# A change to a kernel

A Trainium2 kernel in Tile for eight cores. Each change is traced through the code before it is run; then its result is given, and at the end why.

## The inputs

From the reference program:

~~~python
kernel_name = 'mk_conv_seq_d1_conv_nchw1024_735131'
_drawn_inputs = setup_float32
def setup_float32(seed: int = 0):
    np.random.seed(seed)
    _w = jnp.asarray
    def _rec_inputs():
        import jax
        import jax.numpy as jnp
        _gk = jax.random.key(0)
        x = -0.0003929 + 0.9999 * jax.random.normal(jax.random.fold_in(_gk, 1), (16, 1024, 32, 32), jnp.float32)
        return x
    x = _rec_inputs()
    def _L0_conv_setup():
        import jax, jax.numpy as jnp
        import numpy as np
        import math
        B, CIN, CP, H, W = (16, 1024, 512, 32, 32)
        ORDER = 2
        GAMMA = 0.0001
        EPS = 1e-05
        def _rbf_kernel(t, p, g):
            b, c, h, w = t.shape
            n = c * h * w
            tf = t.reshape(b, n)
            pf = p.reshape(b, n)
            gf = g.reshape(b, n)
            beta = math.exp(-2.0 * GAMMA)
            alphas = [math.sqrt((2.0 * GAMMA) ** o / math.factorial(o) * beta) for o in range(ORDER + 1)]
            t_taylor = jnp.stack([jnp.float32(a) * tf ** o for o, a in enumerate(alphas)], axis=1)
            p_taylor = jnp.stack([jnp.float32(a) * pf ** o for o, a in enumerate(alphas)], axis=1)
            att = jnp.einsum('bkn,bn->bk', p_taylor, gf)
            out = jnp.einsum('bk,bkn->bn', att, t_taylor)
            return out.reshape(b, c, h, w)
        key = jax.random.key(0)
        k = jax.random.split(key, 5)
        x = jax.random.normal(k[0], (B, CIN, H, W), dtype=jnp.float32)
        s_in = 1.0 / math.sqrt(CIN)
        s_p = 1.0 / math.sqrt(CP)
        Wt = jax.random.normal(k[1], (CP, CIN), dtype=jnp.float32) * s_in
        Wp = jax.random.normal(k[2], (CP, CIN), dtype=jnp.float32) * s_in
        Wg = jax.random.normal(k[3], (CP, CIN), dtype=jnp.float32) * s_in
        Wz = jax.random.normal(k[4], (CIN, CP), dtype=jnp.float32) * s_p
        gn_w = jnp.ones((CIN,), dtype=jnp.float32)
        gn_b = jnp.zeros((CIN,), dtype=jnp.float32)
        return {'x': x, 'Wt': Wt, 'Wp': Wp, 'Wg': Wg, 'Wz': Wz, 'gn_w': gn_w, 'gn_b': gn_b}
    _L0_conv_all = _L0_conv_setup()
    _L0_conv_in = {k: v for k, v in _L0_conv_all.items() if k in ('Wt', 'Wp', 'Wg', 'Wz', 'gn_w', 'gn_b', )}
    del _L0_conv_all
    return {
        "x": x,
        "L0_conv_Wt": _L0_conv_in["Wt"],
        "L0_conv_Wp": _L0_conv_in["Wp"],
        "L0_conv_Wg": _L0_conv_in["Wg"],
        "L0_conv_Wz": _L0_conv_in["Wz"],
        "L0_conv_gn_w": _L0_conv_in["gn_w"],
        "L0_conv_gn_b": _L0_conv_in["gn_b"],
    }
def setup_float32(seed=0):
    import zlib
    import numpy as np
    out = dict(_drawn_inputs(seed))
    spreads = {'L0_conv_gn_w': (1.0, 0.2), 'L0_conv_gn_b': (0.0, 0.1)}
    factors = {'L0_conv_Wt': 8.0, 'L0_conv_Wp': 8.0}
    for name, (base, spread) in spreads.items():
        noise = np.random.default_rng([zlib.crc32(name.encode()), seed]).standard_normal(out[name].shape)
        drawn = base * np.exp(spread * noise) if base else spread * noise
        out[name] = jnp.asarray(drawn.astype(out[name].dtype))
    for name, factor in factors.items():
        out[name] = (out[name] * factor).astype(out[name].dtype)
    return out
def setup_inputs():
    return {k: jnp.asarray(v).astype(jnp.bfloat16) for k, v in setup_float32(0).items()}
~~~

## The kernel

This version passes the check below.

~~~python
import math
import numpy as np
import concourse.bass as bass
from concourse import mybir
from concourse.libnrt import PhysicalAddress, get_dma_mask_from_physical
from concourse.masks import make_identity
from concourse.replica_groups import logical_to_physical_core_id
BF = mybir.dt.bfloat16
F32 = mybir.dt.float32
ALU = mybir.AluOpType
ACTF = mybir.ActivationFunctionType
ET = mybir.EngineType
GAMMA = 0.0001
EPS = 1e-05
BETA = math.exp(-2.0 * GAMMA)
ALPHA2 = [((2.0 * GAMMA) ** o) / math.factorial(o) * BETA for o in range(3)]
NW = 8
PX = 256
KC = 8
IB = 4
JB = 8
NSLOT = 3
TOTAL = 1024.0 * 1024.0
CLASSES = [(1,), (2, 4), (6, 5), (3,), (7,)]
NCLS = len(CLASSES)
FIRST = [(n, i) for n in "pgt" for i in range(IB)]
ORDER = [(n, i) for h in (0, 2) for n in "pg" for i in (h, h + 1)] + [("t", i) for i in range(IB)]
def input_shard_spec():
    chip = ("core_a", "core_b", "hbm")
    return {
        "x": ("core_a", None, ("core_b", "hbm"), None),
        "L0_conv_Wg": (None, chip),
        "L0_conv_Wt": (None, chip),
        "L0_conv_Wz": (chip, None),
    }
def _route(arm):
    rank = arm.logical % 8
    parity = arm.pa.node_id & 1
    dst = logical_to_physical_core_id(arm.logical - rank, parity, trn_type="TRN2")
    mask = get_dma_mask_from_physical(arm.pa.phys, dst)
    return rank, PhysicalAddress.from_phys(dst), mask
def kernel(tc, ins, outs):
    nc = tc.nc
    x, out = ins["x"], outs[0]
    xv = x.rearrange("b (k p) h w -> b p k (h w)", p=128)
    ov = out.rearrange("b (j p) h w -> b p j (h w)", p=128)
    wp, wg, wt, wz = (ins["L0_conv_W" + c] for c in "pgtz")
    groups = [list(range(8))]
    tab = np.zeros((8, 8, 128), np.float32)
    for a in range(8):
        tab[a, (a // 4) * 4:(a // 4) * 4 + 4] = 1.0
    masks = nc.inline_tensor(tab, name="quad_masks")
    att_scale = np.array([[ALPHA2[0], ALPHA2[1], ALPHA2[2]] * 3], np.float32)
    z_scale = np.array([[128.0 / TOTAL, 128.0 / TOTAL, 1.0 / TOTAL]], np.float32)
    scales = nc.inline_tensor(np.concatenate([att_scale, z_scale], axis=1), name="stat_scales")
    from contextlib import ExitStack
    with ExitStack() as es:
        const = es.enter_context(tc.sbuf_pool(name="const", bufs=1))
        nat = es.enter_context(tc.sbuf_pool(name="nat", bufs=1))
        work = es.enter_context(tc.sbuf_pool(name="work", bufs=2))
        small = es.enter_context(tc.sbuf_pool(name="small", bufs=3))
        ps = es.enter_context(tc.psum_pool(name="ps", bufs=7))
        pss = es.enter_context(tc.psum_pool(name="pss", bufs=1))
        ident = const.tile([128, 128], BF, name="ident")
        warm = const.tile([128, 512], BF, name="warm")
        nc.vector.memset(warm[:], 0.0)
        make_identity(nc, ident[:])
        ones = const.tile([128, 1], F32, name="ones")
        nc.vector.memset(ones[:], 1.0)
        xs = [const.tile([128, KC, PX], BF, name=f"x{w}") for w in range(NW)]
        wTp = const.tile([128, IB, KC, 128], BF, name="wTp")
        wTx = {n: const.tile([128, KC, 512], BF, name=f"wT_{n}") for n in "gt"}
        wzx = const.tile([128, JB, 257], F32, name="wzT")
        wzb = wzx[:].bitcast(BF)
        natp = nat.tile([128, IB, 1024], BF, name="nat_p")
        natx = {n: nat.tile([128, IB, 128], BF, name=f"nat_{n}") for n in "gtz"}
        part = {n: nat.tile([128, 512], BF, name=f"part_{n}") for n in "gt"}
        part["z"] = nat.tile([128, 257], F32, name="part_z")
        gnw = const.tile([128, JB], BF, name="gnw")
        gnb = const.tile([128, JB], BF, name="gnb")
        mask = const.tile([8, 128], F32, name="mask")
        scl = const.tile([1, 12], F32, name="scl")
        rs = wzx[:, :, 256]
        grp = [2] * (NW - 1) + [3]
        attg = [const.tile([8, 3 * grp[w]], F32, name=f"attg{w}") for w in range(NW)]
        zg = [const.tile([8, 3], F32, name=f"zg{w}") for w in range(NW)]
        arow = [const.tile([1, 3 * grp[w]], F32, name=f"arow{w}") for w in range(NW)]
        zrow = [const.tile([1, 3], F32, name=f"zrow{w}") for w in range(NW)]
        recv = [const.tile([128, 7, JB * PX], BF, name=f"recv{s}") for s in range(NSLOT)]
        pview = wp.rearrange("(i p) c -> p i c", p=128)
        nc.sync.dma_start(out=natp[:, 0, :], in_=pview[:, 0, :])
        nc.sync.dma_start(out=natx["g"][:], in_=wg.rearrange("(i p) c -> p i c", p=128))
        nc.sync.dma_start(out=xs[0][:, 0:4], in_=xv[0, :, 0:4])
        nc.sync.dma_start(out=xs[0][:, 4:8], in_=xv[0, :, 4:8])
        nc.sync.dma_start(out=natp[:, 1, :], in_=pview[:, 1, :])
        nc.sync.dma_start(out=natx["t"][:], in_=wt.rearrange("(i p) c -> p i c", p=128))
        nc.sync.dma_start(out=natx["z"][:], in_=wz.rearrange("p (i c) -> p i c", c=128))
        for i in (2, 3):
            nc.sync.dma_start(out=natp[:, i, :], in_=pview[:, i, :])
        pid = nc.sync.partition_id()
        nc.sync.dma_start(out=mask[:], in_=masks[bass.ds(pid, 1)].rearrange("a r f -> (a r) f"))
        nc.sync.dma_start(out=scl[:], in_=scales[:, :])
        with nc.allow_non_contiguous_dma(reason="1024 parameters"):
            nc.sync.dma_start(out=gnw[:], in_=ins["L0_conv_gn_w"].rearrange("(j p) -> p j", p=128))
            nc.sync.dma_start(out=gnb[:], in_=ins["L0_conv_gn_b"].rearrange("(j p) -> p j", p=128))
        PARTS = [((0, JB),)] * (NW - 2) + [((0, 4), (4, 8)), ((0, 2), (2, 8))]
        shared = [t[:] for t in attg + zg + recv + [wTx["g"], wTx["t"], wzx]]
        nsem = 3 * NW + 1 + NW + 3 + NCLS * (NW + 2)
        cc = es.enter_context(tc.collective(replica_groups=groups, shared_outs=shared, sems=nsem))
        pool = iter(cc.sems)
        att_sem, z_sem, credit_sem, sent_sem = ([next(pool) for _ in range(NW)] for _ in range(4))
        own_sem = next(pool)
        gather_sem = {n: next(pool) for n in "gtz"}
        out_sem = {(w, h, c): next(pool) for w in range(NW) for h in range(len(PARTS[w])) for c in range(NCLS)}
        own = [0]
        es.enter_context(tc.manual_schedule(engines={ET.PE, ET.DVE, ET.Activation}))
        flip = [0]
        def evac(dst, src):
            flip[0] ^= 1
            if flip[0]:
                nc.vector.tensor_copy(dst, src)
            else:
                nc.scalar.copy(dst, src)
        def transpose_p(i):
            pt = ps.tile([128, KC, 128], BF, name="pt", tag="mm")
            for k in range(KC):
                nc.tensor.transpose(pt[:, k, :], natp[:, i, k * 128:(k + 1) * 128], ident[:])
            nc.vector.tensor_copy(wTp[:, i], pt[:])
        def gather(n, dst):
            pt = ps.tile([128, IB, 128], BF, name="pt", tag="mm")
            for i in range(IB):
                nc.tensor.transpose(pt[:, i, :], natx[n][:, i, :], ident[:])
            to = part[n][:, 0:256].bitcast(BF) if n == "z" else part[n][:]
            nc.scalar.copy(to, pt[:].rearrange("p i c -> p (i c)"))
            inc = cc.remote_dma_broadcast_einops(dst[:], part[n][:], remote_sem=gather_sem[n],
                                                 repeat="R p f -> S p R f", local_sem=own_sem)
            own[0] += nc.gpsimd.remote_dma_broadcast_local_sem_inc
            cc.wait_inc(gather_sem[n], inc, acquire=[dst[:]])
        def row_sums():
            junk = work.tile([128, 512], BF, name="junk", bufs=1)
            nc.scalar.activation(junk[:], natx["z"][:].rearrange("p i c -> p (i c)"), ACTF.Identity,
                                 accum_out=part["z"][:, 256:257])
        def wT(n, i, k):
            return wTp[:, i, k, :] if n == "p" else wTx[n][:, k, i * 128:(i + 1) * 128]
        st = {}
        def proj_block(n, w, i):
            single = grp[w] == 3 and n == "g" and i >= 2
            if i % 2 == 0 or single:
                st[w][n] = ps.tile([128, 1 if single else 2, PX], F32, name="pp", tag="mm")
            pt = st[w][n]
            for k in range(KC):
                nc.tensor.matmul(pt[:, 0 if single else i % 2, :], lhsT=wT(n, i, k), rhs=xs[w][:, k, :],
                                 start=(k == 0), stop=(k == KC - 1))
                if k == 3:
                    yield
        def pg_stats(w, h, pp, pg_, direct=False):
            a = st[w]["att"]
            d = pp.shape[1]
            m = work.tile([128, 2, PX], F32, name="pgm")
            m2 = work.tile([128, 2, PX], BF, name="pgm2", bufs=1)
            if direct:
                gs = work.tile([128, 512], BF, name="junk", bufs=1)
                copy, g = gs[:, 0:d * PX].rearrange("p (d f) -> p d f", f=PX), pg_
            else:
                gs = work.tile([128, 2, PX], F32, name="gs")
                copy = g = gs[:, 0:d]
            def product():
                nc.vector.scalar_tensor_tensor(out=m[:, 0:d], in0=pp, scalar=1.0, in1=g, op0=ALU.mult,
                                               op1=ALU.mult, accum_out=a[:, 3 * h + 1:3 * h + 2])
            if direct:
                product()
            nc.scalar.activation(copy, pg_, ACTF.Identity, accum_out=a[:, 3 * h:3 * h + 1])
            if not direct:
                product()
            nc.vector.scalar_tensor_tensor(out=m2[:, 0:d], in0=pp, scalar=1.0, in1=m[:, 0:d], op0=ALU.mult,
                                           op1=ALU.mult, accum_out=a[:, 3 * h + 2:3 * h + 3])
        def fold_send(stat, n, scale, gath, sem, row):
            pt = pss.tile([128, 16], F32, name="pst", tag="small")
            nc.tensor.matmul(pt[0:1, 0:n], lhsT=ones[:], rhs=stat[:], start=True, stop=True)
            scaled = nc.vector.tensor_tensor(out=row[:], in0=pt[0:1, 0:n], in1=scale, op=ALU.mult)
            inc = cc.remote_dma_broadcast_einops(gath[:], row[:], remote_sem=sem, repeat="R p f -> S (R p) f",
                                                 local_sem=own_sem)
            own[0] += nc.gpsimd.remote_dma_broadcast_local_sem_inc
            cc.wait_inc(sem, inc, acquire=[gath[:]])
            return scaled
        def att_fold(w):
            st[w]["arow"] = fold_send(st[w]["att"], 3 * grp[w], scl[:, 0:3 * grp[w]], attg[w], att_sem[w], arow[w])
        def z_fold(w):
            st[w]["row"] = fold_send(st[w]["zst"], 3, scl[:, 9:12], zg[w], z_sem[w], zrow[w])
        def att_recv(w):
            pt = pss.tile([128, 16], F32, name="pst", tag="small")
            nc.tensor.matmul(pt[:, 0:3 * grp[w]], lhsT=mask[:], rhs=attg[w][:], start=True, stop=True)
            c = small.tile([128, 3], F32, name="coef")
            nc.vector.tensor_reduce(out=c[:], in_=pt[:, 0:3 * grp[w]].rearrange("p (h c) -> p c h", c=3),
                                    op=ALU.add, axis=mybir.AxisListType.X)
            st[w]["c"] = c
            st[w]["u"] = work.tile([128, IB, PX], BF, name="u")
            st[w]["y"] = work.tile([128, IB, PX], BF, name="y")
        def make_y(w, h):
            t, u, y, c = (st[w][n] for n in ("tt", "u", "y", "c"))
            s = slice(2 * h, 2 * h + 2)
            nc.vector.tensor_scalar(out=u[:, s], in0=t[:, s], scalar1=c[:, 2:3], scalar2=c[:, 1:2],
                                    op0=ALU.mult, op1=ALU.add)
            nc.vector.tensor_tensor(out=y[:, s], in0=u[:, s], in1=t[:, s], op=ALU.mult)
        def make_bias(w):
            b = st[w]["b"] = small.tile([128, JB], F32, name="bias")
            nc.vector.tensor_scalar(out=b[:], in0=rs, scalar1=st[w]["c"][:, 0:1], scalar2=None, op0=ALU.mult)
        def z_tile(w, j):
            if j == 0:
                st[w]["z"] = work.tile([128, JB, PX], BF, name="z")
                st[w]["zs"] = small.tile([128, JB, 6], F32, name="zs")
            d = 1 if w == NW - 1 else 2
            if j % d == 0:
                st[w]["pz", j // d] = ps.tile([128, d, PX], F32, name="pz", tag="mm")
        def z_mm(w, j, blocks):
            d = 1 if w == NW - 1 else 2
            for i in blocks:
                nc.tensor.matmul(st[w]["pz", j // d][:, j % d, :], lhsT=wzb[:, j, i * 128:(i + 1) * 128],
                                 rhs=st[w]["y"][:, i, :], start=(i == 0), stop=(i == IB - 1))
        def z_out(w, j):
            d = 1 if w == NW - 1 else 2
            if j % d == d - 1:
                pt = st[w]["pz", j // d]
                for jj in range(j - d + 1, j + 1):
                    nc.vector.bn_stats(out=st[w]["zs"][:, jj, :], in_=pt[:, jj % d, :])
                nc.scalar.copy(st[w]["z"][:, j - d + 1:j + 1], pt[:])
        def z_stats(w):
            zs = st[w]["zs"]
            b = st[w]["b"]
            zst = small.tile([128, 3], F32, name="zst")
            v = zs[:].rearrange("p j (h c) -> p j h c", c=3)
            mp = small.tile([128, JB, 2], F32, name="mp")
            nc.vector.scalar_tensor_tensor(out=mp[:], in0=v[:, :, :, 1], scalar=1.0,
                                           in1=b[:].unsqueeze(2).broadcast_to([128, JB, 2]),
                                           op0=ALU.mult, op1=ALU.add, accum_out=zst[:, 0:1])
            sq = small.tile([128, JB, 2], F32, name="sq")
            nc.vector.scalar_tensor_tensor(out=sq[:], in0=mp[:], scalar=1.0, in1=mp[:],
                                           op0=ALU.mult, op1=ALU.mult, accum_out=zst[:, 1:2])
            nc.vector.tensor_reduce(out=zst[:, 2:3], in_=v[:, :, :, 2], op=ALU.add, axis=mybir.AxisListType.XY)
            st[w]["zst"] = zst
        def z_recv(w):
            pt = pss.tile([128, 16], F32, name="pst", tag="small")
            nc.tensor.matmul(pt[:, 0:3], lhsT=mask[:], rhs=zg[w][:], start=True, stop=True)
            if w == NW - 1:
                s = pt
            else:
                s = small.tile([128, 3], F32, name="zsum")
                nc.vector.tensor_copy(s[:], pt[:, 0:3])
            r = small.tile([128, 2], F32, name="rstd")
            nc.vector.tensor_scalar(out=r[:, 0:1], in0=s[:, 0:1], scalar1=s[:, 0:1], scalar2=s[:, 1:2],
                                    op0=ALU.mult, op1=ALU.subtract)
            nc.vector.scalar_tensor_tensor(out=r[:, 0:1], in0=s[:, 2:3], scalar=EPS, in1=r[:, 0:1],
                                           op0=ALU.add, op1=ALU.subtract)
            nc.scalar.activation(r[:, 0:1], r[:, 0:1], ACTF.Sqrt)
            st[w]["zsum"], st[w]["r"] = s, r
        def z_affine(w):
            s, r = st[w]["zsum"], st[w]["r"]
            B = small.tile([128, JB], F32, name="B")
            nc.vector.scalar_tensor_tensor(out=B[:], in0=st[w]["b"][:], scalar=s[:, 0:1], in1=gnw[:],
                                           op0=ALU.subtract, op1=ALU.mult)
            nc.vector.reciprocal(r[:, 1:2], r[:, 0:1])
            A = small.tile([128, JB], F32, name="A")
            nc.vector.tensor_scalar(out=A[:], in0=gnw[:], scalar1=r[:, 1:2], scalar2=None, op0=ALU.mult)
            nc.vector.scalar_tensor_tensor(out=B[:], in0=B[:], scalar=r[:, 1:2], in1=gnb[:],
                                           op0=ALU.mult, op1=ALU.add)
            st[w]["A"], st[w]["B"] = A, B
            st[w]["o"] = work.tile([128, JB, PX], BF, name="o")
        def scale(w, j, on_act):
            z, A, B = st[w]["z"], st[w]["A"], st[w]["B"]
            if on_act:
                nc.scalar.activation(z[:, j], z[:, j], ACTF.Identity, bias=B[:, j:j + 1], scale=A[:, j:j + 1])
            else:
                nc.vector.tensor_scalar(out=z[:, j], in0=z[:, j], scalar1=A[:, j:j + 1], scalar2=B[:, j:j + 1],
                                        op0=ALU.mult, op1=ALU.add)
        def add_x(w, s_, engine=nc.vector):
            engine.tensor_tensor(out=st[w]["o"][:, s_], in0=st[w]["z"][:, s_], in1=xs[w][:, s_], op=ALU.add)
        def credit(w):
            if NSLOT <= w < NW:
                st.setdefault("credit", {})[w] = cc.remote_sem_update_broadcast(
                    credit_sem[w], release=[recv[w % NSLOT][:]], local_sem=own_sem)
                own[0] += st["credit"][w].ins.local_sem_inc()
        def ship(w, late=0):
            parts = PARTS[w]
            slot, o = recv[w % NSLOT], st[w]["o"]
            cls = {r: c for c, ranks in enumerate(CLASSES) for r in ranks}
            of = o[:].rearrange("p j f -> p (j f)")
            if w >= NSLOT:
                cc.wait_inc(credit_sem[w], st["credit"][w].ins.remote_sem_inc(), block_collective=True)
            def sent(v, n):
                cc.wait_inc(sent_sem[v], n, acquire_for_writing=[st[v]["o"][:]], block_collective=True)
            for arm in tc.SwitchCoreId([ET.Pool, ET.SP], n=256):
                rank, pa, emask = _route(arm)
                if rank:
                    engines = bin(emask).count("1")
                    if w:
                        sent(w - 1, engines * len(PARTS[w - 1]))
                    for h, (j0, j1) in enumerate(parts):
                        f = slice(j0 * PX, j1 * PX)
                        cc.remote_dma(slot[:, rank - 1, f], of[:, f], remote_sem=out_sem[w, h, cls[rank]], pid=pa.pnc,
                                      routing_id=pa.rid, dma_engine_mask=emask, local_sem=sent_sem[w])
                    if w == NW - 1:
                        sent(w, engines * len(parts))
                    continue
                todo = pieces(w)
                for piece in todo[:len(todo) - late]:
                    store(arm, w, *piece)
        def pieces(w):
            own_first = [(h, c) for h in range(len(PARTS[w])) for c in (None, 0)]
            rest = [(h, c) for h in range(len(PARTS[w])) for c in range(1, NCLS)]
            if w >= NW - 2:
                return own_first[:2] + rest[:NCLS - 1] + own_first[2:] + rest[NCLS - 1:]
            return own_first + rest
        def store(arm, w, h, c, after=None):
            j0, j1 = PARTS[w][h]
            f = slice(j0 * PX, j1 * PX)
            slot = recv[w % NSLOT]
            halves = [(j, min(j + 4, j1)) for j in range(j0, j1, 4)] if j1 - j0 == JB else [(j0, j1)]
            if c is None:
                for a, b in halves:
                    nc.sync.dma_start(out=ov[w, :, a:b, 0:PX], in_=st[w]["o"][:, a:b])
                return
            total = 0
            for r in CLASSES[c]:
                src = logical_to_physical_core_id(arm.logical + r, arm.pa.node_id & 1, trn_type="TRN2")
                total += bin(get_dma_mask_from_physical(src, arm.pa.phys)).count("1")
            cc.wait_inc(out_sem[w, h, c], total, acquire=[slot[:, r - 1, f] for r in CLASSES[c]])
            for r in CLASSES[c]:
                b = (r // 4) * NW + w
                for a, e in halves:
                    dma = nc.sync.dma_start(out=ov[b, :, a:e, (r % 4) * PX:(r % 4 + 1) * PX],
                                            in_=slot[:, r - 1, a * PX:e * PX].rearrange("p (j f) -> p j f", f=PX))
                    if after is not None:
                        tc.add_manual_dep(dma.ins, after.ins.name, mybir.DependencyInfo(mybir.DependencyClass.Sync, mybir.DependencyReason.DATA))
        def ship_late(w, late, after):
            for arm in tc.SwitchCoreId([ET.Pool, ET.SP], n=256):
                if arm.logical % 8 == 0:
                    for piece in pieces(w)[-late:]:
                        store(arm, w, *piece, after=st[NW - 1][after])
        def run(hooks, k):
            for f, *args in hooks.get(k, ()):
                f(*args)
        def project(w, hooks, first=False):
            st[w] = {"att": small.tile([128, 3 * grp[w]], F32, name="att")}
            pend = {}
            for idx, (n, i) in enumerate(FIRST if first else ORDER):
                for _ in proj_block(n, w, i):
                    run(hooks, idx - 0.5)
                h = i // 2
                if n == "p":
                    pend[h] = st[w][n]
                    if grp[w] == 3 and i == 3:
                        pend[h] = work.tile([128, 2, PX], F32, name="gs")
                        nc.scalar.copy(pend[h][:], st[w][n][:])
                elif n == "g" and grp[w] == 3 and i >= 2:
                    pg_stats(w, i - 1, pend[h][:, i - 2:i - 1], st[w][n][:], direct=True)
                elif n == "g" and i % 2:
                    if grp[w] == 2:
                        pg_stats(w, h, pend[h][:], st[w][n][:])
                    else:
                        st[w]["first"] = pend[h][:], st[w][n][:]
                elif n == "t" and i % 2:
                    if h == 0:
                        st[w]["tt"] = work.tile([128, IB, PX], BF, name="t", bufs=3)
                    nc.scalar.copy(st[w]["tt"][:, i - 1:i + 1], st[w][n][:])
                run(hooks, idx)
        def zphase(w):
            ahead = 4 if w == NW - 1 else 0
            for j in range(ahead):
                z_tile(w, j)
                z_mm(w, j, range(0, 2))
            for j in range(JB):
                if j >= ahead:
                    z_tile(w, j)
                z_mm(w, j, range(2 if j < ahead else 0, IB))
                z_out(w, j)
            z_stats(w)
        def scales_pool(w, js):
            z, A, B = st[w]["z"], st[w]["A"], st[w]["B"]
            for j in js:
                nc.gpsimd.tensor_scalar(out=z[:, j], in0=z[:, j], scalar1=A[:, j:j + 1], scalar2=B[:, j:j + 1],
                                        op0=ALU.mult, op1=ALU.add)
        def first_stats(w):
            pg_stats(w, 0, *st[w]["first"])
        def scales(w, js, every):
            for j in js:
                scale(w, j, j % every != 0)
        def load_x(w):
            nc.scalar.dma_start(out=xs[w][:], in_=xv[w])
        def keep_warm(n):
            for _ in range(n):
                pt = ps.tile([128, 512], F32, name="pw", tag="mm")
                nc.tensor.matmul(pt[:], lhsT=warm[:, 0:128], rhs=warm[:], start=True, stop=True)
        keep_warm(5)
        L = slice(0, 4), slice(4, 8)
        transpose_p(0)
        gather("g", wTx["g"])
        project(0, {0: [(transpose_p, 1), (gather, "t", wTx["t"]), (row_sums,), (gather, "z", wzx)],
                    1: [(transpose_p, 2), (transpose_p, 3)], 4: [(load_x, 1)], 9: [(att_fold, 0)],
                    10: [(load_x, 2)]}, first=True)
        for w in range(1, NW):
            last = w == NW - 1
            hooks = {k / 2: [] for k in range(-1, 23)}
            recv_y = [(att_recv, w - 1), (make_y, w - 1, 0), (make_y, w - 1, 1), (make_bias, w - 1)]
            if w == 1:
                for v in range(3, NW):
                    hooks[2 * (v - 3)].append((load_x, v))
            if not last:
                hooks[1] += recv_y
                hooks[3].append((zphase, w - 1))
                hooks[4.5].append((z_fold, w - 1))
                hooks[5].append((credit, w))
                late = 0.5 if w == 2 else 0
                hooks[8 + late] += [(z_recv, w - 1), (z_affine, w - 1), (scales, w - 1, range(1, 8, 2), 2)]
                hooks[9] += [(att_fold, w), (scales, w - 1, range(0, 8, 2), 2)]
                hooks[10.5].append((add_x, w - 1, L[0]))
                hooks[11] += [(add_x, w - 1, L[1]), (ship, w - 1)]
            else:
                hooks[0.5] += recv_y
                hooks[2].append((zphase, w - 1))
                hooks[3.5] += [(z_fold, w - 1), (first_stats, w)]
                hooks[4].append((credit, w))
                hooks[6.5] += [(z_recv, w - 1)]
                hooks[7] += [(z_affine, w - 1), (scale, w - 1, 0, True), (scales_pool, w - 1, (2, 6, 7))]
                hooks[8] += [(att_fold, w), (scale, w - 1, 1, False), (scale, w - 1, 3, False),
                             (add_x, w - 1, L[0])]
                hooks[10] += [(att_recv, w), (make_y, w, 0), (scale, w - 1, 5, True)]
            project(w, hooks)
        make_y(w, 1)
        make_bias(w)
        scale(w - 1, 4, False)
        add_x(w - 1, L[1])
        ship(w - 1, 5)
        zphase(w)
        z_fold(w)
        ship_late(w - 1, 5, "row")
        keep_warm(8)
        z_recv(w)
        z_affine(w)
        for j0, j1 in PARTS[w]:
            scales(w, range(j0, j1), 2)
            add_x(w, slice(j0, j1))
        ship(w)
        cc.wait_inc(own_sem, own[0], acquire_for_writing=[t[:] for t in arow + zrow + list(part.values())], block_collective=True)
~~~

## The check

Each version is built for the chip and then run in the instruction-level simulator with its race detector on. The run must end, and the outputs must be finite and agree with the reference within bounds. A version can fail by a data race, a semaphore race, a deadlock, NaN or inf, wrong values, a read of memory that it has not written, or a refusal by the build. The simulator fills memory that was never written with NaN and refuses most reads of bytes that still belong to an earlier tile. Tile gives a tile its slot at its first write; tiles of one tag take their slots in the order in which the code first writes them, while other ready work may be reordered; a deadlock over slots is found when the kernel is built. The race detector takes semaphore waits and drains, with what follows from them, as order. Queue order serves between TensorE's matmuls and transposes, except in the row-tile case below; on another engine it does not order a compute instruction's write after an earlier compute instruction's read, whatever the distance. It also counts as data races, when nothing orders them, two engines on one PSUM bank and 32-partition quadrant, reads included; two matmuls from different row tiles of one tiling mode into one bank and quadrant; and two Pool instructions in which different Q7 cores both read or both write the same 16 partitions, the cores being counted from each operand's start partition. A wait on an engine's compute instruction covers its earlier compute instructions. Most reads of SBUF or PSUM bytes last written under another tensor's name are refused, padding included.

## Change 1, to the kernel above

~~~diff
--- before.py
+++ after.py
@@ -65,7 +65,7 @@
         warm = const.tile([128, 512], BF, name="warm")
         nc.vector.memset(warm[:], 0.0)
         make_identity(nc, ident[:])
-        ones = const.tile([128, 1], F32, name="ones")
+        ones = const.tile([128, 1], BF, name="ones")
         nc.vector.memset(ones[:], 1.0)
         xs = [const.tile([128, KC, PX], BF, name=f"x{w}") for w in range(NW)]
         wTp = const.tile([128, IB, KC, 128], BF, name="wTp")
@@ -78,14 +78,17 @@
         part["z"] = nat.tile([128, 257], F32, name="part_z")
         gnw = const.tile([128, JB], BF, name="gnw")
         gnb = const.tile([128, JB], BF, name="gnb")
-        mask = const.tile([8, 128], F32, name="mask")
+        mask_f = const.tile([8, 128], F32, name="mask_f")
+        mask = const.tile([8, 128], BF, name="mask")
         scl = const.tile([1, 12], F32, name="scl")
         rs = wzx[:, :, 256]
         grp = [2] * (NW - 1) + [3]
-        attg = [const.tile([8, 3 * grp[w]], F32, name=f"attg{w}") for w in range(NW)]
-        zg = [const.tile([8, 3], F32, name=f"zg{w}") for w in range(NW)]
-        arow = [const.tile([1, 3 * grp[w]], F32, name=f"arow{w}") for w in range(NW)]
-        zrow = [const.tile([1, 3], F32, name=f"zrow{w}") for w in range(NW)]
+        def message(n):
+            return 3 * n + n % 2
+        attg = [const.tile([8, message(3 * grp[w])], BF, name=f"attg{w}") for w in range(NW)]
+        zg = [const.tile([8, message(3)], BF, name=f"zg{w}") for w in range(NW)]
+        arow = [const.tile([1, message(3 * grp[w])], BF, name=f"arow{w}") for w in range(NW)]
+        zrow = [const.tile([1, message(3)], BF, name=f"zrow{w}") for w in range(NW)]
         recv = [const.tile([128, 7, JB * PX], BF, name=f"recv{s}") for s in range(NSLOT)]
         pview = wp.rearrange("(i p) c -> p i c", p=128)
         nc.sync.dma_start(out=natp[:, 0, :], in_=pview[:, 0, :])
@@ -98,7 +101,7 @@
         for i in (2, 3):
             nc.sync.dma_start(out=natp[:, i, :], in_=pview[:, i, :])
         pid = nc.sync.partition_id()
-        nc.sync.dma_start(out=mask[:], in_=masks[bass.ds(pid, 1)].rearrange("a r f -> (a r) f"))
+        nc.sync.dma_start(out=mask_f[:], in_=masks[bass.ds(pid, 1)].rearrange("a r f -> (a r) f"))
         nc.sync.dma_start(out=scl[:], in_=scales[:, :])
         with nc.allow_non_contiguous_dma(reason="1024 parameters"):
             nc.sync.dma_start(out=gnw[:], in_=ins["L0_conv_gn_w"].rearrange("(j p) -> p j", p=128))
@@ -114,6 +117,8 @@
         out_sem = {(w, h, c): next(pool) for w in range(NW) for h in range(len(PARTS[w])) for c in range(NCLS)}
         own = [0]
         es.enter_context(tc.manual_schedule(engines={ET.PE, ET.DVE, ET.Activation}))
+        for t in arow[-1:] + zrow:
+            nc.vector.memset(t[:], 0.0)
         flip = [0]
         def evac(dst, src):
             flip[0] ^= 1
@@ -174,22 +179,34 @@
                 product()
             nc.vector.scalar_tensor_tensor(out=m2[:, 0:d], in0=pp, scalar=1.0, in1=m[:, 0:d], op0=ALU.mult,
                                            op1=ALU.mult, accum_out=a[:, 3 * h + 2:3 * h + 3])
+        def upper(t, n):
+            return t[:, 0:2 * n].rearrange("p (n h) -> p n h", h=2)[:, :, 1]
         def fold_send(stat, n, scale, gath, sem, row):
             pt = pss.tile([128, 16], F32, name="pst", tag="small")
-            nc.tensor.matmul(pt[0:1, 0:n], lhsT=ones[:], rhs=stat[:], start=True, stop=True)
-            scaled = nc.vector.tensor_tensor(out=row[:], in0=pt[0:1, 0:n], in1=scale, op=ALU.mult)
+            hi = upper(stat[:].bitcast(BF), n)
+            lo = small.tile([128, 9], BF, name="lo")
+            nc.vector.tensor_tensor(out=lo[:, 0:n], in0=stat[:], in1=hi, op=ALU.subtract)
+            nc.tensor.matmul(pt[0:1, 0:n], lhsT=ones[:], rhs=hi, start=True, stop=False)
+            nc.tensor.matmul(pt[0:1, 0:n], lhsT=ones[:], rhs=lo[:, 0:n], start=False, stop=True)
+            rowf = row[:, 0:2 * n].bitcast(F32)
+            nc.vector.tensor_tensor(out=rowf, in0=pt[0:1, 0:n], in1=scale, op=ALU.mult)
+            done = nc.vector.tensor_tensor(out=row[:, 2 * n:3 * n], in0=rowf, in1=upper(row, n), op=ALU.subtract)
             inc = cc.remote_dma_broadcast_einops(gath[:], row[:], remote_sem=sem, repeat="R p f -> S (R p) f",
                                                  local_sem=own_sem)
             own[0] += nc.gpsimd.remote_dma_broadcast_local_sem_inc
             cc.wait_inc(sem, inc, acquire=[gath[:]])
-            return scaled
+            return done
+        def fold_recv(gath, n):
+            pt = pss.tile([128, 16], F32, name="pst", tag="small")
+            nc.tensor.matmul(pt[:, 0:n], lhsT=mask[:], rhs=upper(gath, n), start=True, stop=False)
+            nc.tensor.matmul(pt[:, 0:n], lhsT=mask[:], rhs=gath[:, 2 * n:3 * n], start=False, stop=True)
+            return pt
         def att_fold(w):
             st[w]["arow"] = fold_send(st[w]["att"], 3 * grp[w], scl[:, 0:3 * grp[w]], attg[w], att_sem[w], arow[w])
         def z_fold(w):
             st[w]["row"] = fold_send(st[w]["zst"], 3, scl[:, 9:12], zg[w], z_sem[w], zrow[w])
         def att_recv(w):
-            pt = pss.tile([128, 16], F32, name="pst", tag="small")
-            nc.tensor.matmul(pt[:, 0:3 * grp[w]], lhsT=mask[:], rhs=attg[w][:], start=True, stop=True)
+            pt = fold_recv(attg[w], 3 * grp[w])
             c = small.tile([128, 3], F32, name="coef")
             nc.vector.tensor_reduce(out=c[:], in_=pt[:, 0:3 * grp[w]].rearrange("p (h c) -> p c h", c=3),
                                     op=ALU.add, axis=mybir.AxisListType.X)
@@ -239,8 +256,7 @@
             nc.vector.tensor_reduce(out=zst[:, 2:3], in_=v[:, :, :, 2], op=ALU.add, axis=mybir.AxisListType.XY)
             st[w]["zst"] = zst
         def z_recv(w):
-            pt = pss.tile([128, 16], F32, name="pst", tag="small")
-            nc.tensor.matmul(pt[:, 0:3], lhsT=mask[:], rhs=zg[w][:], start=True, stop=True)
+            pt = fold_recv(zg[w], 3)
             if w == NW - 1:
                 s = pt
             else:
@@ -390,12 +406,14 @@
             for _ in range(n):
                 pt = ps.tile([128, 512], F32, name="pw", tag="mm")
                 nc.tensor.matmul(pt[:], lhsT=warm[:, 0:128], rhs=warm[:], start=True, stop=True)
+        def convert_mask():
+            nc.vector.tensor_copy(mask[:], mask_f[:])
         keep_warm(5)
         L = slice(0, 4), slice(4, 8)
         transpose_p(0)
         gather("g", wTx["g"])
         project(0, {0: [(transpose_p, 1), (gather, "t", wTx["t"]), (row_sums,), (gather, "z", wzx)],
-                    1: [(transpose_p, 2), (transpose_p, 3)], 4: [(load_x, 1)], 9: [(att_fold, 0)],
+                    1: [(transpose_p, 2), (transpose_p, 3)], 4: [(load_x, 1)], 8: [(convert_mask,)], 9: [(att_fold, 0)],
                     10: [(load_x, 2)]}, first=True)
         for w in range(1, NW):
             last = w == NW - 1
~~~

### Trace

**Step 1. Hunks, in order.**
- `ones` changes from F32 to BF, [128,1].
- `mask_f` (F32, [8,128]) is new, and `mask` becomes BF. `message(n) = 3n + n%2` sizes `attg`, `zg`, `arow`, `zrow`, all now BF.
- The mask DMA now lands in `mask_f`.
- DVE memsets are added on `arow[-1:] + zrow`.
- `upper` is new. `fold_send` splits values into a high and a low bf16 part, with a new tile `lo` in pool `small`. `fold_recv` is new, on PSUM tag `small`. `att_recv` and `z_recv` call it.
- `convert_mask` is a DVE copy hooked at index 8 of `project(0)`.
- No semaphore is added.

**Step 2. Message sizes and the bitcast.** For windows 0 to 6, n=6: message(6)=18. For window 7, n=9: 27+1=28. For z, n=3: 9+1=10. In `rowf = row[:, 0:2 * n].bitcast(F32)` the slice holds 12, 18 or 6 bf16 elements, giving 6, 9 or 3 floats. Row widths 18, 28 and 10 are even, so the row pitch also divides into whole 4-byte words, and the start is offset 0. `scale` is `scl[:, 0:6]`, `scl[:, 0:9]` or `scl[:, 9:12]`: the shapes agree. The tail `row[:, 2n:3n]` has n elements: 12:18, 18:27, 6:9. Nothing runs past a row.

**Step 3. Is every sent byte written first?** The broadcast sends `row[:]` whole. For n=6, elements 0..11 and 12..17 are written, all 18. For n=9, element 27 is left over; for n=3, element 9 is left over. `for t in arow[-1:] + zrow: nc.vector.memset(t[:], 0.0)` writes exactly those tiles, ahead of any fold on the same tracked tiles. The later `tensor_tensor` overwrites part of the memset bytes; both are DVE accesses to one tile, for which Tile generates the ordering. Element 27 of `arow7` and element 9 of each `zrow` hold 0. The never-written-memory question ends at that memset.

**Step 4. Which half is the high half?** `upper` takes index 1 of each pair of bf16 elements, the higher address, hence the sign, exponent and top mantissa bits of a little-endian float. The VectorE section that calls `SRC_0` the low 16 bits and `SRC_0_HI` the next element fits this. For a stat s, hi is s truncated to 8 significant bits, and `lo = stat - hi` is computed in fp32 and rounded to bf16. The remainder is below about 2^-7 of s, and its rounding about 2^-9 of that, so roughly 2^-16 relative error remains. The row repeats the scheme: `row[:, 2n:3n] = rowf - upper(row, n)`. The receiver adds `upper(gath, n)` and `gath[:, 2n:3n]`, the same positions. The low halves of the floats are sent but never used as values.

**Step 5. Could that error be amplified?** The variance is s2 + EPS + s1 - s0². The mean comes from the output plus `rs*c0`, with signs of the Wz row sums mixed over 1024 channels, so s0² does not dominate s1. The attention sums add 128 partition values of mixed sign; errors near 2^-16 of each stay far below the bf16 rounding of `y`, `z` and `o`. Values stay within tolerance.

**Step 6. PE operands and accumulation.** `ones` is BF and both `hi` and `lo` are BF; `mask` is BF and both `gath` slices are BF. No fp32/bf16 mix remains, and `ones` has no other reader. The moving operand steps by two elements along the free dimension, which is a legal pattern. Output is F32 PSUM, n ≤ 9 of 16 columns. The first matmul has `start=True, stop=False`, the second `start=False, stop=True`, on identical output. The Trainium skill's PSUM page says the first clears the bits of the bank over the written quadrants and the next adds where the bit is set. Does another group start in that bank between them? `pss` has one buffer, used only by the `pst` tiles, and the two calls are adjacent. For M=1, quadrant 0 is marked; a later `fold_recv` begins with `start=True` over all four quadrants, so stale bits are cleared.

**Step 7. One-slot `pst` chain.** `fold_send` allocates it; its last reader is the `rowf` multiply, since `done` reads only SBUF. `fold_recv` allocates next in code order, read by `tensor_reduce` or the copy to `zsum`. In the last window `s = pt` lives through `z_affine`, with no `pst` after it. PE waits on an earlier DVE instruction each time, so no cycle forms.

**Step 8. `lo` and `stat`.** `lo` has three slots. Window 1 writes it for `z_fold(0)` at 4.5, then `att_fold(1)` at 9; each release needs only the fold's own second matmul. `stat` columns: in window 0 the p/g pairs end at index 7 and the fold is at 9. In window 7, `first_stats` runs at 3.5 and the single blocks at 6 and 7, the fold at 8: nine columns written. DVE mixes F32 and BF inputs on equal start partitions, which does not invoke the quadrant hazard.

**Step 9. Mask.** `mask` is written by `convert_mask` at index 8 of window 0; the first reader is `att_recv(0)` at hook 1 of window 1. `mask_f` is filled by a sync DMA that waits for none of this compute. The tracked RAW covers both hops.

**Step 10. Same-engine and cross-engine order.** `rowf` is written and read by the next DVE instruction. The Trainium skill's VectorE page warns that queue order alone reads stale data there; Tile tracks tile accesses and emits the wait, since both views belong to `row`. The broadcast reads `row` after `done`. `return done` gives `ship_late` an instruction whose `.ins.name` exists; it is later than the old one, harmless. Rows and gather tiles are one per window, so no reuse arises, and the final `own_sem` wait lists the rows unchanged.

**Step 11. Space, in bytes per partition, tiles padded to 32.** `recv` 86016, `xs` 32768, `wTp` 8192, `wTx` 16384, `wzx` 8224, `ident`+`warm` 1280: 152864. `nat`: 8192+3072+2048+1056=14368, giving 167232. `work`: junk 1024, pgm 4096, pgm2 1024, gs 4096, t 6144, u and y 8192, z and o 16384: 40960, giving 208192. `small` before: 608×3=1824. Small constants before: ones, gnw, gnb 96, mask 512, scl 64, attg 288, zg 256, arow 288, zrow 256: 1760. Total before 211776. Added: BF mask 256, attg and arow +224 each (24→32 becomes 36→64 for seven windows), lo 96: +800, total 212576. Against about 212,800 usable bytes, about 200 remain. Any hidden allocation by the builder is not printed. By the printed lines it fits.

**Step 12. Weighing.** No race, unwritten read or illegal operand was found. The riskiest new access is the broadcast of the padded rows, closed by `for t in arow[-1:] + zrow: nc.vector.memset(t[:], 0.0)`. The remaining doubt is the margin of about 200 bytes, which would show as a build refusal. The forecast is a pass.

Verdict before the run: it passes the check (chance of passing: 82 in 100).

### Result

The version passed the check.

## Why change 1 passed

A near version read memory that it had not written, or went out of bounds:

~~~text
concourse.bass_interp.WorkerFailure: Worker process crashed during simulation: 3 (exit code 1), 4 (exit code 1), 6 (exit code 1), 7 (exit code 1), 8 (exit code 1)
Worker 3 raised RuntimeError: Attempt to read data for sbuf tensor arow7_168 (id: 56) accessed memory that's partially uninitialized
(The other workers' errors are in this exception's `raised`, and on stderr.)
~~~

From that version to this one:

~~~diff
--- before.py
+++ after.py
@@ -118,5 +118,5 @@
         own = [0]
         es.enter_context(tc.manual_schedule(engines={ET.PE, ET.DVE, ET.Activation}))
-        for t in zrow:
+        for t in arow[-1:] + zrow:
             nc.vector.memset(t[:], 0.0)
         flip = [0]
~~~

The easiest place to break was the odd-length message. `message(n)` returns `3 * n + n % 2`, so `arow7` holds 28 bf16 elements for n = 9 and each `zrow` holds 10 for n = 3. `fold_send` writes only `row[:, 0:2 * n]` (through `rowf`) and `row[:, 2 * n:3 * n]`. That is 27 and 9 elements, so the last one of each is left untouched. The broadcast sends `row[:]` whole, so that element is read.

`for t in arow[-1:] + zrow:` with `nc.vector.memset(t[:], 0.0)` gives it a value before any fold. `arow0` to `arow6` need no memset: n = 6 gives 18 elements and all 18 are written.

The near version cleared only `zrow`. Its run stopped on `arow7`, "partially uninitialized", which matches the single missing element 27. The only line that differs is the one adding `arow[-1:]`.

The deciding rule, that most reads of unwritten bytes are refused, padding included, comes from the check's statement and the message. On receipt the pad is never used: `fold_recv` reads `upper(gath, n)` and `gath[:, 2 * n:3 * n]`.

The values hold because each fp32 number travels as its upper half plus a bf16 remainder. The two matmuls then add them with `start=True, stop=False` and `start=False, stop=True`.

On a chip. No chip run of this version is shown, and a pass in the simulator leaves that open.

The trace in hindsight. Step 3 decided it: it counted element 27 of `arow7` and element 9 of each `zrow` as unwritten by the fold, and closed both at the memset. The near version's message confirms the `arow7` half; no run of a version without the `zrow` memset is shown.

Step 11's sum recounts to 212576 bytes, about 200 below the usable space of about 212,800.

The pass settles two open doubts: the build found space, including any allocation that is not printed, and the precision loss stays within the check. Step 5 reached the latter by estimate, not by computing the cancellation in the sums. Steps 3 and 10 lean on Tile ordering accesses to one tile, which its description supports.

To carry over. When a message row is padded to an even length and sent whole, count the elements the compute writes for every row length in use, and find the line that writes each left-over element before the send.
